# A change to a kernel

A Trainium2 kernel in raw Bass. Each change is traced through the code before it is run; then its result is given, and at the end why.

## The inputs

The reference program's inputs, by name, type and shape:

~~~text
x: float32 [2, 512, 1024]
ctx_4096: float32 [2, 1024, 1024]
g_xattn: float32 [1]
g_ffn: float32 [1]
L0_xattn_x1_scale: float32 [1]
L0_xattn_x1_zp: float32 [1]
L0_xattn_x2_scale: float32 [1]
L0_xattn_x2_zp: float32 [1]
L0_ffn_router_w: float32 [1024, 16]
L0_ffn_router_b: float32 [16]
L0_ffn_router_bias: float32 [16]
L0_ffn_ew1: float32 [16, 1024, 256]
L0_ffn_eb1: float32 [16, 256]
L0_ffn_ew2: float32 [16, 1024, 256]
L0_ffn_eb2: float32 [16, 256]
L0_ffn_ew3: float32 [16, 256, 1024]
L0_ffn_eb3: float32 [16, 1024]
L0_ffn_sw1: float32 [1024, 512]
L0_ffn_sb1: float32 [512]
L0_ffn_sw2: float32 [1024, 512]
L0_ffn_sb2: float32 [512]
L0_ffn_sw3: float32 [512, 1024]
L0_ffn_sb3: float32 [1024]
~~~

## The kernel

This version passes the check below. Parts that the changes do not touch are left out, as marked.

~~~python
import concourse.bass as bass
from concourse import mybir
from contextlib import ExitStack
F32, F16, I32, I16 = mybir.dt.float32, mybir.dt.float16, mybir.dt.int32, mybir.dt.int16
ALU = mybir.AluOpType
ACT = mybir.ActivationFunctionType
AX = mybir.AxisListType.X
P = 128
B, S, D = 2, 512, 1024
KC = D // P
NT = B * S // P
TB = NT // B
E, INTER = 16, 256
GROUPS = 4
SI = 2 * INTER
SC = SI // P
HC = INTER // P
TOPK = 2
SLOTS = TOPK
XLINKS = 3 + NT
QMAX = 255.0
HALF = 128.0
XS = 16.0
WS = 16.0
HS = 0.25
UPS = XS * WS
# ... lines 27 to 29 left out
def build(nc, x, ctx_in, g_xattn, g_ffn, x1_scale, x1_zp, x2_scale, x2_zp, router_w, router_b, router_bias,
# ... lines 31 to 35 left out
    with es:
        def sb(name, shape, dt):
            return es.enter_context(nc.sbuf_tensor(name, shape, dt))
        sems = {}
        def sem(name):
            sems[name] = es.enter_context(nc.semaphore(name))
            return sems[name]
        X = sb("X", [P, NT, D], F32)
# ... lines 44 to 46 left out
        rows = sb("rows", [P, 2, D], F32)
        areaQ = sb("areaQ", [P, 3072], F32)
        wrow = sb("wrow", [P, 2, 2 * D], F16)
        areaW = sb("areaW", [P, 8192], F32)
        SW3 = sb("SW3", [P, 2, SC, D], F16)
# ... lines 52 to 58 left out
        XT = view(areaT, 0, 8192, F16, "p (h k t) -> p h k t", h=2, k=KC)
        Q2 = view(area2, 0, 4096, F16, "p (k n) -> p k n", k=KC)
        Q1T = view(areaQ, 0, 2048, F16, "p (j k t) -> p j k t", j=TB, k=KC)
        QB = view(areaQ, 2048, 1024, F16, "p (a n) -> p a n", a=2)
        CTX0 = view(areaT, 0, 8192, F32, "p (k n) -> p k n", k=KC)
        SW = view(areaW, 0, 8192, F16, "p (h c k n) -> p h c k n", h=2, c=2 * SC, k=KC)
        HT = view(areaH, 0, 2048, F16, "p (h c t) -> p h c t", h=2, c=SC)
        W12F = ring[:, :, :].rearrange("p a n -> p (a n)").rearrange("p (k n) -> p k n", k=KC)
        W3F = [ring[:, 2 * j:2 * j + 2, :] for j in range(SLOTS)]
        W12S = [view(a, 0, 4096, F16, "p (h k n) -> p h k n", h=2, k=KC) for a in (area2, areaW)]
        W3S = [view(areaW, 4096 + 2048 * j, 2048, F16, "p (h c n) -> p h c n", h=2, c=HC) for j in range(SLOTS)]
        W3X = view(areaW, 0, 2048, F16, "p (h c n) -> p h c n", h=2, c=HC)
        HX = view(areaW, 2048, 2048, F16, "p (h c t) -> p h c t", h=2, c=HC)
# ... lines 72 to 81 stand in the diff
        RW = sb("RW", [P, KC, 2, E], F16)
        rb = sb("rb", [P, 2, E], F32)
        sbT = sb("sbT", [P, 2, SC], F32)
        sc6 = sb("sc6", [P, 8], F32)
        sc1 = sb("sc1", [6, 1], F32)
        scx = sb("scx", [6, P], F32)
        cf = sb("cf", [P, 16], F32)
        stats = sb("stats", [P, NT, 12], F32)
        mv = sb("mv", [P, NT, 2], F32)
        lnA = sb("lnA", [P, NT], F32)
        lnB = sb("lnB", [P, NT], F32)
# ... lines 93 to 97 left out
        idh = sb("idh", [P, P], F16)
        onesh = sb("onesh", [P, P], F16)
# ... lines 100 to 108 left out
        PS = es.enter_context(nc.psum_tensor("PS", [P, 8, 512], F32))
        def bank16(b):
            return PS[:, b, :].bitcast(F16).rearrange("p (k t) -> p k t", k=KC)
# ... lines 112 to 127 left out
        seen = small(E // 2, dt=F16)
        m16 = small(E)
        CE, spread = lg, t1
        sA = small(8 + E)
        sB = small(8 + E)
        GR = view(areaQ, 1024, 2048, F32, "p (j b t) -> p j b t", j=SLOTS, b=B)
# ... lines 134 to 139 stand in the diff
        DN_BANK = (6, 0, 2, 4, 6, 0, 2, 4)
        WROW = [wrow[:, i % 2, :] for i in range(NT)]
        for q in range(2):
            WROW[2 + q] = SW3[:, 0, 2 * q:2 * q + 2, :].rearrange("p a n -> p (a n)")
            WROW[TB + 2 + q] = ring[:, q, :].bitcast(F16)
        x_in = [sem(f"x_in{i}") for i in range(NT)]
        ring_in = [sem(f"ring_in{i}") for i in range(4)]
        c0_in = [sem(f"c0_in{i}") for i in range(KC)]
        small_in, bias_in = sem("small_in"), sem("bias_in")
        sc_wide, sc_T, sc_rdy = sem("sc_wide"), sem("sc_T"), sem("sc_rdy")
        consts, ident_rdy, v_chain = sem("consts"), sem("ident_rdy"), sem("v_chain")
# ... lines 151 to 158 stand in the diff
        r1_done = sem("r1_done")
        at_done, at_read = sem("at_done"), sem("at_read")
        ln_xs, ln_hi, ln_lo = sem("ln_xs"), sem("ln_hi"), sem("ln_lo")
        tk_T, tk_hi, tk_lo = sem("tk_T"), sem("tk_hi"), sem("tk_lo")
        rw_hi, rw_lo = sem("rw_hi"), sem("rw_lo")
        su_done, su_silu, su_hf, su_hi, su_lo = sem("su_done"), sem("su_silu"), sem("su_hf"), sem("su_hi"), sem("su_lo")
        sd_done, sd_read = sem("sd_done"), sem("sd_read")
        lg_done, lg_read, lg_sub, lg_exp = sem("lg_done"), sem("lg_read"), sem("lg_sub"), sem("lg_exp")
        m_rdy, cnt_done, el_rdy = sem("m_rdy"), sem("cnt_done"), sem("el_rdy")
        gate_rdy, gate_T, gateT_rdy, gd_out, g_in = sem("gate_rdy"), sem("gate_T"), sem("gateT_rdy"), sem("gd_out"), sem("g_in")
        s3_in, b3_in, eb_in = sem("s3_in"), sem("b3_in"), [sem("eb_in0"), sem("eb_in1")]
        w12_in, w12_hi, w12_lo = [sem(f"w12_in{q}") for q in range(4)], sem("w12_hi"), sem("w12_lo")
        w3_in, w3_hi, w3_lo = [sem("w3_in0"), sem("w3_in1")], sem("w3_hi"), sem("w3_lo")
        eu_done, eu_silu, eu_gated = sem("eu_done"), sem("eu_silu"), sem("eu_gated")
        eu_hf, eu_hi, eu_lo = sem("eu_hf"), sem("eu_hi"), sem("eu_lo")
        dn_done, y_rdy, y_out, rows_fin = sem("dn_done"), sem("y_rdy"), sem("y_out"), sem("rows_fin")
        further, x_chain = sem("further"), sem("x_chain")
        xw_in, xw_hi, xw_lo = [sem(f"xw_in{q}") for q in range(4)], sem("xw_hi"), sem("xw_lo")
        xw3_in, xw3_hi, xw3_lo = sem("xw3_in"), sem("xw3_hi"), sem("xw3_lo")
        xb_in, xg_rdy, xg_T, xgT_rdy = sem("xb_in"), sem("xg_rdy"), sem("xg_T"), sem("xgT_rdy")
        xgd_out, xg_in = sem("xgd_out"), sem("xg_in")
        xu_done, xu_silu, xu_gated = sem("xu_done"), sem("xu_silu"), sem("xu_gated")
        xu_hf, xu_hi, xu_lo = sem("xu_hf"), sem("xu_hi"), sem("xu_lo")
        xd_done, xd_read = sem("xd_done"), sem("xd_read")
        block = es.enter_context(nc.Block())
        CHUNKS = ([("sw", 0, c) for c in range(2 * SC)] + [("ctx", 1, k) for k in range(KC)]
# ... lines 185 to 191 left out
        def consumed(r):
            kind, b, k = CHUNKS[r]
            if kind == "ctx":
                return c_int, b * KC + k + 1
            if kind == "sw":
                return lo_done(k)
            return sw_lo, SW3_LO + k + 1
        def chosen(eng):
            eng.wait_ge(el_rdy, 1)
# ... lines 201 to 210 stand in the diff
                    sp.wait_ge(*consumed(r - 4))
                if kind == "sw":
                    w = sw1 if k % 2 == 0 else sw2
                    sp.dma_start(ring[:, r % 4, :].rearrange("p (k n) -> p k n", k=KC),
                                 w.rearrange("(k p) n -> p k n", p=P)[:, :, (k // 2) * P:(k // 2 + 1) * P])\
                        .then_inc(ring_in[r % 4], 16)
                    return
                rs = slice(k * P, (k + 1) * P)
                src = ctx_in[b, rs, :] if kind == "ctx" else sw3[rs, :]
# ... lines 220 to 227 stand in the diff
            sp.dma_start(rb[:, 1, :], router_bias.partition_broadcast(P)).then_inc(bias_in, 16)
            sp.dma_start(RW32[:, :, :], router_w.rearrange("(k p) e -> p k e", p=P)).then_inc(bias_in, 16)
            def turn_q1(i):
                sp.wait_ge(x_q, i + 1)
                if i == TB:
                    sp.wait_ge(at_done, TB)
                sp.dma_start_transpose(Q1T[:, i % TB, :, :], QB[:, i % 2, :]).then_inc(q1t_in[i % 2], 16)
            def turn_tokens(i):
                sp.wait_ge(ln_hi, i + 1)
                sp.wait_ge(ln_lo, i + 1)
# ... lines 238 to 315 left out
            for i in range(NT):
                if i < NT - 1:
                    sp.wait_ge(y_rdy, 2 * i + 2)
                    sp.dma_start(out_rows[i * P:(i + 1) * P, :], X[:, i, :]).then_inc(y_out, 16)
                    continue
                for h in range(2):
                    hs = slice(h * 512, (h + 1) * 512)
                    sp.wait_ge(y_rdy, 2 * i + h + 1)
                    sp.dma_start(out_rows[i * P:(i + 1) * P, hs], X[:, i, hs]).then_inc(y_out, 16)
            sp.wait_ge(y_out, 16 * (NT + 1))
        @block.gpsimd
        def _(pool):
            nc.gpsimd.memset(idf[:, :], 0.0).then_inc(consts, 1)
            pool.wait_ge(consts, 1)
            nc.gpsimd.affine_select(out=idf[:, :], in_=idf[:, :], compare_op=ALU.not_equal, fill=1.0, base=0,
                                    pattern=[[-1, P]], channel_multiplier=1).then_inc(ident_rdy, 1)
            nc.gpsimd.memset(idh[:, :], 0.0).then_inc(consts, 1)
            nc.gpsimd.memset(mhalf[:, :], -0.5).then_inc(consts, 1)
            nc.gpsimd.memset(onesh[:, :], 1.0).then_inc(consts, 1)
            pool.wait_ge(consts, 4)
            nc.gpsimd.affine_select(out=idh[:, :], in_=idh[:, :], compare_op=ALU.not_equal, fill=1.0, base=0,
                                    pattern=[[-1, P]], channel_multiplier=1).then_inc(ident_rdy, 1)
            nc.gpsimd.iota(iota[:, :], pattern=[[1, 32]], base=0, channel_multiplier=0,
                           allow_small_or_imprecise_dtypes=True).then_inc(consts, 1)
            nc.gpsimd.iota(desc[:, :], pattern=[[-1, E]], base=E, channel_multiplier=0,
                           allow_small_or_imprecise_dtypes=True).then_inc(consts, 1)
            def rstd(lo, n, tiles):
                pool.wait_ge(mv_rdy, tiles)
                nc.gpsimd.tensor_tensor(lnR[:, lo:lo + n], lnV[:, lo:lo + n], mhalf[:, 0:n], ALU.pow)\
# ... lines 345 to 356 stand in the diff
                pool.wait_ge(g_in, 16)
                pool.wait_ge(eu_silu, u + 1)
                nc.gpsimd.tensor_tensor(SA[:, u % 2, :], SA[:, u % 2, :], GR[:, j, b, :], ALU.mult).then_inc(eu_gated, 1)
            for u in range(8):
# ... lines 361 to 371 left out
        def _(act):
            scalars = (x1_scale, x1_zp, x2_scale, x2_zp, g_xattn, g_ffn)
            for n in range(len(scalars)):
                act.dma_start(sc1[n:n + 1, 0:1], scalars[n].rearrange("(a n) -> a n", a=1)).then_inc(small_in, 16)
            act.wait_ge(consts, 4)
            nc.scalar.activation(cf[:, 13:14], mhalf[:, 0:1], ACT.Silu)
# ... lines 378 to 384 stand in the diff
                                     scale=lnA[:, i:i + 1]).then_inc(x_int, 1)
            def quant_ctx(b, k):
                n = b * KC + k
                if b:
                    arrived(act, RING_AT["ctx", b, k])
                    src = ring[:, RING_AT["ctx", b, k] % 4, :]
                else:
                    act.wait_ge(c0_in[k], 16)
                    src = CTX0[:, k, :]
                if n >= 2:
                    act.wait_ge(q2_rdy, n - 1)
                nc.scalar.activation(QI[:, n % 2, :], src, ACT.Relu, bias=cf[:, 12:13],
                                     scale=cf[:, 2:3]).then_inc(c_int, 1)
            def hi_chunk(kind, k):
                r = RING_AT[kind, 0, k]
                arrived(act, r)
                if kind == "sw":
                    dst = SW[:, 0, k, :, :].rearrange("p k n -> p (k n)")
                else:
                    dst = SW3[:, 0, k, :]
# ... lines 405 to 423 stand in the diff
            def tk_lo_evac(i):
                act.wait_ge(tk_T, 2 * i + 2)
                nc.scalar.activation(XT[:, 1, :, i * P:(i + 1) * P], bank16(1), ACT.Copy).then_inc(tk_lo, 1)
            def su_silu_of(u):
# ... lines 428 to 430 left out
                nc.scalar.activation(SA[:, u % 2, :], PS[:, SU_BANK[u], :], ACT.Silu,
                                     bias=sbT[:, 0, u % SC:u % SC + 1], scale=1.0 / UPS).then_inc(su_silu, 1)
            def su_hi_of(u):
                act.wait_ge(su_hf, u + 1)
                if u == SC:
                    act.wait_ge(sd_done, TB)
                nc.scalar.activation(HT[:, 0, u % SC, :], SA[:, u % 2, :], ACT.Copy, scale=HS / UPS).then_inc(su_hi, 1)
            def small_work():
# ... lines 439 to 455 stand in the diff
                ln_rows(i)
                tk_hi_evac(i)
                tk_lo_evac(i)
                if i >= 2:
                    hi_chunk("sw", i + 2)
            for c in range(6, 8):
                hi_chunk("sw", c)
# ... lines 463 to 471 left out
            for k in range(4):
                quant_ctx(1, k)
            su_silu_of(2)
            quant_ctx(1, 4)
            quant_ctx(1, 5)
            su_hi_of(2)
# ... lines 478 to 483 stand in the diff
            su_hi_of(3)
            hi_chunk("sw3", 2)
            hi_chunk("sw3", 3)
# ... lines 487 to 490 left out
            def split_up_quarter(signal, count, got, j, q):
                act.wait_ge(signal, count)
                ks = slice(2 * q, 2 * q + 2)
                nc.scalar.activation(W12S[j][:, 0, ks, :], W12F[:, ks, :], ACT.Copy, scale=WS).then_inc(got, 1)
            def eu_silu_of(u):
# ... lines 496 to 503 left out
                nc.scalar.activation(SA[:, u % 2, :], PS[:, EU_BANK[u], :], ACT.Silu, bias=ebc[:, j, 0, u % 2:u % 2 + 1],
                                     scale=1.0 / UPS).then_inc(eu_silu, 1)
            def eu_hi_of(u):
                j, b, c = u // 4, u // 2 % 2, u % 2
                act.wait_ge(eu_hf, u + 1)
                nc.scalar.activation(HE[b][:, 0, j * HC + c, :], SA[:, u % 2, :], ACT.Copy, scale=HS / UPS)\
# ... lines 510 to 531 left out
            with act.If(n > SLOTS):
                act.wait_ge(eu_done, 8)
                with act.Fori(SLOTS, n) as a:
# ... lines 535 to 540 left out
                    for u in range(4):
                        act.wait_ge(xu_done, 4 * a - 8 + u + 1)
                        nc.scalar.activation(SA[:, u % 2, :], PS[:, 4 + 2 * (u % 2), :], ACT.Silu,
                                             bias=ebc[:, SLOTS, 0, u % 2:u % 2 + 1], scale=1.0 / UPS).then_inc(xu_silu, 1)
                        act.wait_ge(xu_hf, 4 * a - 8 + u + 1)
                        nc.scalar.activation(HX[:, 0, u % 2, u // 2 * S:(u // 2 + 1) * S], SA[:, u % 2, :], ACT.Copy,
                                             scale=HS / UPS).then_inc(xu_hi, 1)
# ... lines 548 to 553 left out
        def _(dve):
            chain = [0]
            def link(ins):
                chain[0] += 1
                ins.then_inc(v_chain, 1)
                dve.wait_ge(v_chain, chain[0])
            v = nc.vector
            norms = [0]
            def bn(i):
                for h in range(2):
                    ins = v.bn_stats(stats[:, i, 6 * h:6 * h + 6], X[:, i, h * 512:(h + 1) * 512])
                link(ins)
                link(v.bn_aggr(mv[:, i, :], stats[:, i, :]))
                v.tensor_scalar(lnV[:, i:i + 1], mv[:, i, 1:2], EPS, None, ALU.add).then_inc(mv_rdy, 1)
            def coefs(lo, n, scale_ap, scale, off_ap):
                sl = slice(lo, lo + n)
                norms[0] += 1
                dve.wait_ge(rstd_rdy, norms[0])
                link(v.tensor_scalar(lnA[:, sl], lnR[:, sl], scale_ap if scale_ap is not None else scale, None, ALU.mult))
                ins = v.scalar_tensor_tensor(lnB[:, sl], mv[:, sl, 0], -1.0, lnA[:, sl], ALU.mult, ALU.mult)
                if off_ap is None:
                    ins.then_inc(coef2, 1)
                    return
                link(ins)
                v.tensor_scalar(lnB[:, sl], lnB[:, sl], off_ap, None, ALU.add).then_inc(coef1, 1)
            def clamp_x(i):
                dve.wait_ge(x_int, i + 1)
                if i >= 2:
                    dve.wait_ge(q1_T, min(i - 1, TB))
                if i >= TB + 2:
                    dve.wait_ge(q1t_in[i % 2], 16)
                v.tensor_scalar(QB[:, i % 2, :], QI[:, 2 + i % 2, :], QMAX, -HALF, ALU.min, ALU.add).then_inc(x_q, 1)
            def evac_q1(i):
                dve.wait_ge(q1_T, i + 1)
                v.tensor_copy(Q1T[:, i, :, :], bank16(2 + i % 2)).then_inc(q1_rdy, 1)
            def clamp_ctx(b, k):
                dve.wait_ge(c_int, b * KC + k + 1)
# ... lines 591 to 597 stand in the diff
                if k == KC - 1:
                    ins.then_inc(s2_rdy, 1)
                else:
                    link(ins)
            def lo_chunk(kind, k):
                r = RING_AT[kind, 0, k]
                dve.wait_ge(sw_hi, (k if kind == "sw" else 2 * SC + k) + 1)
                if kind == "sw":
                    lo, hi = (SW[:, h, k, :, :].rearrange("p k n -> p (k n)") for h in (1, 0))
                else:
                    lo, hi = SW3[:, 1, k, :], SW3[:, 0, k, :]
                v.scalar_tensor_tensor(lo, ring[:, r % 4, :], WS, hi, ALU.mult, ALU.subtract).then_inc(sw_lo, 1)
            def row_terms(b):
                dve.wait_ge(r1_done, b + 1)
                v.tensor_scalar(r1[:, b * TB:(b + 1) * TB], PS[:, 3, 0:TB], cf[:, 7:8], cf[:, 6:7], ALU.mult, ALU.add)\
                    .then_inc(r1_rdy, 1)
            def shared_biases():
# ... lines 615 to 622 stand in the diff
                    .then_inc(at_read, 1)
                dve.wait_ge(at_read, i + 1)
            def ln2_lo(i):
                dve.wait_ge(ln_xs, i + 1)
                dve.wait_ge(ln_hi, i + 1)
                v.tensor_tensor(WROW[i][:, D:2 * D], rows[:, i % 2, :], WROW[i][:, 0:D], ALU.subtract)\
                    .then_inc(ln_lo, 1)
            def su_gate(u):
                dve.wait_ge(su_silu, u + 1)
                v.scalar_tensor_tensor(SA[:, u % 2, :], PS[:, SU_BANK[u] + 1, :], sbT[:, 1, u % SC:u % SC + 1],
                                       SA[:, u % 2, :], ALU.add, ALU.mult).then_inc(su_hf, 1)
            def su_low(u):
                dve.wait_ge(su_hi, u + 1)
                v.scalar_tensor_tensor(HT[:, 1, u % SC, :], SA[:, u % 2, :], HS / UPS, HT[:, 0, u % SC, :], ALU.mult,
                                       ALU.subtract).then_inc(su_lo, 1)
# ... lines 638 to 640 left out
            def sd_evac(i):
                dve.wait_ge(sd_done, i + 1)
                pb = SD_BANK[i]
                Xi = X[:, i, :].rearrange("p (h n) -> p h n", h=2)
                v.scalar_tensor_tensor(Xi, PS[:, pb:pb + 2, :], cf[:, 11:12], Xi, ALU.mult, ALU.add)\
# ... lines 646 to 721 left out
            def low_down(j):
                for q in range(HC):
                    dve.wait_ge(w3_hi, HC * j + q + 1)
                    v.scalar_tensor_tensor(W3S[j][:, 1, q, :], W3F[j][:, q, :], WS, W3S[j][:, 0, q, :], ALU.mult,
                                           ALU.subtract).then_inc(w3_lo, 1)
            def eu_gate(u):
                j = u // 4
                dve.wait_ge(eu_gated, u + 1)
                v.scalar_tensor_tensor(SA[:, u % 2, :], PS[:, EU_BANK[u] + 1, :], ebu[:, j, u % 2:u % 2 + 1],
                                       SA[:, u % 2, :], ALU.add, ALU.mult).then_inc(eu_hf, 1)
            def eu_low(u):
                j, b, c = u // 4, u // 2 % 2, u % 2
                dve.wait_ge(eu_hi, u + 1)
                v.scalar_tensor_tensor(HE[b][:, 1, j * HC + c, :], SA[:, u % 2, :], HS / UPS, HE[b][:, 0, j * HC + c, :],
                                       ALU.mult, ALU.subtract).then_inc(eu_lo, 1)
            def shared_row():
                dve.wait_ge(s3_in, 16)
                link(v.tensor_scalar(S3, S3, cf[:, 1:2], None, ALU.mult))
            def finish_rows(i):
                dve.wait_ge(ln_hi, i + 1)
                dve.wait_ge(b3_in, 32)
                link(v.scalar_tensor_tensor(X[:, i, :], X[:, i, :], r1[:, i:i + 1], S3, ALU.add, ALU.add))
                link(v.scalar_tensor_tensor(X[:, i, :], B3[0], tgate[:, 0, i:i + 1], X[:, i, :], ALU.mult, ALU.add))
                v.scalar_tensor_tensor(X[:, i, :], B3[1], tgate[:, 1, i:i + 1], X[:, i, :], ALU.mult, ALU.add)\
                    .then_inc(rows_fin, 1)
            def tile_out(i):
                pb = DN_BANK[i]
                for h in range(2):
                    hs = slice(h * 512, (h + 1) * 512)
                    dve.wait_ge(dn_done, 2 * i + h + 1)
                    v.scalar_tensor_tensor(X[:, i, hs], PS[:, pb + h, :], cf[:, 11:12], X[:, i, hs], ALU.mult, ALU.add)\
                        .then_inc(y_rdy, 1)
            dve.wait_ge(x_in[0], 16)
            bn(0)
            dve.wait_ge(small_in, 96)
            v.tensor_copy(scx[:, :], sc1[:, 0:1].to_broadcast([6, P])).then_inc(sc_wide, 1)
# ... lines 758 to 825 stand in the diff
            coefs(TB, 2, cf[:, 3:4], None, sc6[:, 1:2])
            for i in range(TB + 2, NT):
                dve.wait_ge(x_in[i], 16)
                bn(i)
            su_gate(0)
            lo_chunk("sw", 6)
            coefs(TB + 2, 2, cf[:, 3:4], None, sc6[:, 1:2])
            lo_chunk("sw", 7)
            clamp_x(TB)
            clamp_x(TB + 1)
# ... lines 836 to 838 left out
            clamp_ctx(1, 0)
            clamp_x(TB + 2)
            clamp_ctx(1, 1)
            clamp_x(TB + 3)
            for k in range(2, 4):
                clamp_ctx(1, k)
            su_gate(2)
            for k in range(4, 6):
                clamp_ctx(1, k)
            su_low(2)
            for k in range(6, KC):
                clamp_ctx(1, k)
# ... lines 851 to 892 left out
            with dve.If(n > SLOTS):
                with dve.Fori(SLOTS, n) as a:
# ... lines 895 to 906 left out
                    for u in range(4):
                        dve.wait_ge(xu_gated, 4 * a - 8 + u + 1)
                        v.scalar_tensor_tensor(SA[:, u % 2, :], PS[:, 5 + 2 * (u % 2), :], ebu[:, SLOTS, u % 2:u % 2 + 1],
                                               SA[:, u % 2, :], ALU.add, ALU.mult).then_inc(xu_hf, 1)
                        dve.wait_ge(xu_hi, 4 * a - 8 + u + 1)
                        ts = slice(u // 2 * S, (u // 2 + 1) * S)
                        v.scalar_tensor_tensor(HX[:, 1, u % 2, ts], SA[:, u % 2, :], HS / UPS, HX[:, 0, u % 2, ts], ALU.mult,
                                               ALU.subtract).then_inc(xu_lo, 1)
                    for q in range(HC):
                        dve.wait_ge(xw3_hi, 2 * a - 4 + q + 1)
                        v.scalar_tensor_tensor(W3X[:, 1, q, :], W3F[0][:, q, :], WS, W3X[:, 0, q, :], ALU.mult,
                                               ALU.subtract).then_inc(xw3_lo, 1)
                    for i in range(NT):
                        Xi = X[:, i, :].rearrange("p (h n) -> p h n", h=2)
                        dve.wait_ge(xd_done, 8 * a - 16 + i + 1)
                        linked(v.scalar_tensor_tensor(Xi, PS[:, 2 * (i % 2):2 * (i % 2) + 2, :], cf[:, 11:12], Xi, ALU.mult,
                                                      ALU.add))
                        v.scalar_tensor_tensor(X[:, i, :], B3[1], tgate[:, SLOTS, i:i + 1], X[:, i, :], ALU.mult, ALU.add)\
# ... lines 925 to 930 left out
        def _(pe):
            mm = nc.tensor.matmul
            pe.wait_ge(ident_rdy, 1)
            pe.wait_ge(sc_wide, 1)
            nc.tensor.transpose(PS[:, 3, 16:22], scx[:, :], idf[0:6, 0:6]).then_inc(sc_T, 1)
            pe.wait_ge(ident_rdy, 2)
            def transpose_q1(i):
                pe.wait_ge(x_q, i + 1)
                if i >= 2:
                    pe.wait_ge(q1_rdy, i - 1)
                if i == 1:
                    pe.wait_ge(sc_rdy, 1)
                for k in range(KC):
                    last = nc.tensor.transpose(bank16(2 + i % 2)[:, k, :], QB[:, i % 2, k * P:(k + 1) * P], idh[:, :])
# ... lines 945 to 958 stand in the diff
                else:
                    for j in range(2):
                        pe.wait_ge(q1t_in[j], 32)
                    pe.wait_ge(at_read, TB)
                for j in range(TB):
                    for k in range(KC):
                        last = mm(PS[:, 3, j:j + 1], Q1T[:, j, k, :], onesh[:, 0:1], start=(k == 0), stop=(k == KC - 1))
                last.then_inc(r1_done, 1)
            def bias_columns():
                pe.wait_ge(sbr_in, 32)
                nc.tensor.transpose(PS[:, 3, 8:16], sbr[:, :], idf[0:8, 0:8]).then_inc(sb_T, 1)
            def transpose_tokens(i):
# ... lines 971 to 975 left out
                for k in range(KC):
                    last = nc.tensor.transpose(bank16(0)[:, k, :], WROW[i][:, k * P:(k + 1) * P], idh[:, :])
                last.then_inc(tk_T, 1)
                pe.wait_ge(ln_lo, i + 1)
                if i:
                    pe.wait_ge(tk_lo, i)
                for k in range(KC):
                    last = nc.tensor.transpose(bank16(1)[:, k, :], WROW[i][:, D + k * P:D + (k + 1) * P], idh[:, :])
                last.then_inc(tk_T, 1)
            def shared_up(half, c, w, lo=0, hi=S):
                tk = slice(half * S + lo, half * S + hi)
                if half == 0 or c == 3:
                    pe.wait_ge(su_hf, half * SC + (c - 1 if half == 0 else 1))
                if half == 0:
                    pe.wait_ge(*lo_done(2 * c + w))
                for k in range(KC):
                    for n, (wp, xp) in enumerate(((0, 0), (0, 1), (1, 0))):
                        last = mm(PS[:, SU_BANK[half * SC + c] + w, lo:hi], SW[:, wp, 2 * c + w, k, :],
# ... lines 994 to 996 left out
            def first_blocks(i):
# ... lines 998 to 1010 left out
                for c in range(2):
                    for w in range(2):
                        pe.wait_ge(*lo_done(2 * c + w))
                        for k in range(KC):
                            last = mm(PS[:, 4 + 2 * c + w, tk], SW[:, 1, 2 * c + w, k, :], XT[:, 0, k, tk], start=False,
                                      stop=(k == KC - 1))
                    if i == TB - 1:
                        last.then_inc(su_done, 1)
            def shared_down(tile):
                pb, i = SD_BANK[tile], tile % TB
                for h in range(2):
                    hs = slice(h * 512, (h + 1) * 512)
                    for c in range(SC):
                        for n, (hp, wp) in enumerate(((0, 0), (1, 0), (0, 1))):
                            last = mm(PS[:, pb + h, :], HT[:, hp, c, i * P:(i + 1) * P], SW3[:, wp, c, hs],
                                      start=(c == 0 and n == 0), stop=(c == SC - 1 and n == 2))
                last.then_inc(sd_done, 1)
            def router(i):
                o = PS[:, 7, i * 2 * E:(i + 1) * 2 * E]
                for k in range(KC):
                    mm(o, XT[:, 0, k, i * P:(i + 1) * P], RW[:, k, :, :].rearrange("p h e -> p (h e)"),
                       start=(k == 0), stop=False)
                    last = mm(o[:, 0:E], XT[:, 1, k, i * P:(i + 1) * P], RW[:, k, 0, :], start=False,
# ... lines 1034 to 1075 stand in the diff
                first_blocks(i)
            for c in range(2, SC):
                for w in range(2):
# ... lines 1079 to 1096 stand in the diff
                pe.wait_ge(at_read, TB + (1, 2, 3, 1)[i])
                if i == 3:
                    pe.wait_ge(sd_read, 1)
# ... lines 1100 to 1113 left out
            mm(PS[:, 1, 0:E], onesh[:, :], seen, start=True, stop=True).then_inc(cnt_done, 1)
# ... lines 1115 to 1117 left out
            nc.tensor.transpose(PS[0:SLOTS * NT, 1, P:2 * P], gate[:, 0:SLOTS, :].rearrange("p j t -> p (j t)"), idf[:, :])\
# ... lines 1119 to 1122 left out
            def expert_up(u):
                j, b, c = u // 4, u // 2 % 2, u % 2
                if u == 0:
                    pe.wait_ge(su_hf, SC + 3)
                elif u == 1:
                    pe.wait_ge(gateT_rdy, 1)
                elif u == 2:
                    pe.wait_ge(su_hf, SC + 2)
# ... lines 1131 to 1134 left out
                for w in range(2):
                    cs = slice(w * INTER + c * P, w * INTER + (c + 1) * P)
                    for k in range(KC):
                        if k % 2 == 0 and u % 4 == 0 and w == 0:
                            pe.wait_ge(w12_lo, 4 * j + k // 2 + 1)
                        for n, (wp, xp) in enumerate(((0, 0), (0, 1), (1, 0))):
                            last = mm(PS[:, EU_BANK[u] + w, :], W12S[j][:, wp, k, cs], XT[:, xp, k, b * S:(b + 1) * S],
# ... lines 1142 to 1146 left out
            with pe.If(n > SLOTS):
                pe.wait_ge(eu_hf, 8)
                with pe.Fori(SLOTS, n) as a:
# ... lines 1150 to 1152 left out
                    for u in range(4):
                        if u >= 2:
                            pe.wait_ge(xu_hf, 4 * a - 8 + u - 1)
                        for w in range(2):
                            cs = slice(w * INTER + u % 2 * P, w * INTER + (u % 2 + 1) * P)
                            for k in range(KC):
                                for m, (wp, xp) in enumerate(((0, 0), (0, 1), (1, 0))):
                                    last = mm(PS[:, 4 + 2 * (u % 2) + w, :], W12S[0][:, wp, k, cs],
# ... lines 1161 to 1166 left out
                    for i in range(NT):
                        if i >= 2:
                            pe.wait_ge(xd_read, 8 * a - 16 + i - 1)
                        for h in range(2):
                            for c in range(HC):
                                for m, (hp, wp) in enumerate(((0, 0), (1, 0), (0, 1))):
                                    last = mm(PS[:, 2 * (i % 2) + h, :], HX[:, hp, c, i * P:(i + 1) * P],
# ... lines 1174 to 1177 left out
            def tile_down(i):
# ... lines 1179 to 1186 left out
                for h in range(2):
# ... lines 1188 to 1191 left out
                    for s, (ht, q, w3, c) in enumerate(parts):
                        for m, (hp, wp) in enumerate(((0, 0), (1, 0), (0, 1))):
                            last = mm(PS[:, DN_BANK[i] + h, :], ht[:, hp, q, ts], w3[:, wp, c, hs],
# ... lines 1195 to 1221 left out
~~~

## The check

Each version is built for the chip and then run in the instruction-level simulator with its race detector on. The run must end, and the outputs must be finite and agree with the reference within bounds. A version can fail by a data race, a semaphore race, a deadlock, NaN or inf, wrong values, a read of memory that it has not written, or a refusal by the build. The simulator fills memory that was never written with NaN and refuses most reads of bytes that still belong to an earlier tile.

## Change 1, to the kernel above

~~~diff
--- before.py
+++ after.py
@@ -72,10 +72,10 @@
         S3 = wrow[:, 0, :].bitcast(F32)
         QI = sb("QI", [P, 4, D], I16)
         S2 = sb("S2", [P, D], F16)
-        C1 = sb("C1", [P, 2, P], F16)
         sbr = sb("sbr", [8, P], F32)
         B3b = sb("B3b", [P, D], F32)
         B3 = [wrow[:, 1, :].bitcast(F32), B3b[:, :]]
+        CROW = B3b
         ebc = sb("ebc", [P, SLOTS + 1, 2, HC], F32)
         ebu = sb("ebu", [P, SLOTS + 1, HC], F32)
         RW32 = sb("RW32", [P, KC, E], F32)
@@ -134,6 +134,7 @@
         HE = [a[:, :, :].rearrange("p a n -> p (a n)").bitcast(F16).rearrange("p (h q t) -> p h q t", h=2, q=2 * HC)
               for a in (rows, QI)]
         AT_BANK = (0, 4, 6, 2, 0, 2, 4, 6)
+        CROW_BANK = (6, 4)
         SD_BANK = (0, 2, 4, 0)
         SU_BANK = (4, 6, 4, 6, 4, 2, 6, 4)
         EU_BANK = (6, 0, 2, 4, 6, 0, 2, 4)
@@ -151,8 +152,9 @@
         coef1, tanh_rdy, mv_rdy, rstd_rdy = sem("coef1"), sem("tanh_rdy"), sem("mv_rdy"), sem("rstd_rdy")
         var_eps = sem("var_eps")
         x_int, x_q, q1_T, q1_rdy = sem("x_int"), sem("x_q"), sem("q1_T"), sem("q1_rdy")
-        c_int, q2_rdy, s2_rdy, c1_rdy = sem("c_int"), sem("q2_rdy"), sem("s2_rdy"), sem("c1_rdy")
-        r1_rdy, x_r1, coef2 = sem("r1_rdy"), sem("x_r1"), sem("coef2")
+        c_int, q2_rdy, s2_rdy, crow_done = sem("c_int"), sem("q2_rdy"), sem("s2_rdy"), sem("crow_done")
+        r1_rdy, coef2, row_coef = sem("r1_rdy"), sem("coef2"), sem("row_coef")
+        crow_rdy, x0_row, x_row = sem("crow_rdy"), sem("x0_row"), sem("x_row")
         q1t_in, xt_in = [sem("q1t_in0"), sem("q1t_in1")], [sem(f"xt_in{i}") for i in range(TB)]
         sw_hi, sw_lo = sem("sw_hi"), sem("sw_lo")
         sbr_in, sb_T, sbT_rdy = sem("sbr_in"), sem("sb_T"), sem("sbT_rdy")
@@ -201,10 +203,22 @@
             return eng.value_load(nexp[0:1, 0:1], min_val=TOPK, max_val=E)
         @block.sync
         def _(sp):
-            for i in range(TB):
+            def load_tile(i):
                 sp.dma_start(X[:, i, :], x_t[i]).then_inc(x_in[i], 16)
-            for k in range(KC):
+            def load_ctx0(k):
                 sp.dma_start(CTX0[:, k, :], ctx_in[0, k * P:(k + 1) * P, :]).then_inc(c0_in[k], 16)
+            load_tile(0)
+            load_ctx0(0)
+            load_tile(1)
+            for k in range(1, 5):
+                load_ctx0(k)
+            load_tile(2)
+            load_ctx0(5)
+            load_ctx0(6)
+            load_tile(3)
+            load_ctx0(7)
+            sp.dma_start(sbr[0:SC, :], sb1.rearrange("(c p) -> c p", p=P)).then_inc(sbr_in, 16)
+            sp.dma_start(sbr[SC:2 * SC, :], sb2.rearrange("(c p) -> c p", p=P)).then_inc(sbr_in, 16)
             def load_chunk(r):
                 kind, b, k = CHUNKS[r]
                 if r >= 4:
@@ -220,8 +234,6 @@
                 sp.dma_start(ring[:, r % 4, :], src).then_inc(ring_in[r % 4], 16)
             for r in range(4):
                 load_chunk(r)
-            sp.dma_start(sbr[0:SC, :], sb1.rearrange("(c p) -> c p", p=P)).then_inc(sbr_in, 16)
-            sp.dma_start(sbr[SC:2 * SC, :], sb2.rearrange("(c p) -> c p", p=P)).then_inc(sbr_in, 16)
             for i in range(TB, NT):
                 sp.dma_start(X[:, i, :], x_t[i]).then_inc(x_in[i], 16)
             sp.dma_start(rb[:, 0, :], router_b.partition_broadcast(P)).then_inc(bias_in, 16)
@@ -345,12 +357,29 @@
                     .then_inc(rstd_rdy, 1)
             rstd(0, 1, 1)
             rstd(1, 1, 2)
-            rstd(2, 2, TB)
-            for i in range(TB):
+            def add_column_row(i):
+                pool.wait_ge(crow_rdy, i // TB + 1)
+                nc.gpsimd.tensor_tensor(X[:, i, :], X[:, i, :], CROW[:, :], ALU.add).then_inc(x_row, 1)
+            rstd(2, 1, 3)
+            rstd(3, 1, TB)
+            pool.wait_ge(x_int, TB)
+            add_column_row(1)
+            rstd(0, 1, TB + 1)
+            add_column_row(2)
+            rstd(1, 1, TB + 2)
+            add_column_row(3)
+            for i in range(2, TB):
                 rstd(i, 1, TB + i + 1)
             rstd(TB, 2, 2 * TB + 2)
             rstd(TB + 2, 2, 3 * TB)
-            for i in range(TB, NT):
+            pool.wait_ge(x_int, NT)
+            add_column_row(TB)
+            add_column_row(TB + 1)
+            rstd(TB, 1, 3 * TB + 1)
+            add_column_row(TB + 2)
+            rstd(TB + 1, 1, 3 * TB + 2)
+            add_column_row(TB + 3)
+            for i in range(TB + 2, NT):
                 rstd(i, 1, 2 * TB + i + 1)
             def gate_unit(u):
                 j, b = u // 4, u // 2 % 2
@@ -378,7 +407,7 @@
             act.wait_ge(sc_rdy, 1)
             nc.scalar.activation(cf[:, 0:2], sc6[:, 4:6], ACT.Tanh).then_inc(tanh_rdy, 1)
             def quant_x(i):
-                act.wait_ge(coef1, (1, 2, 3, 3, 4, 4, 5, 5)[i])
+                act.wait_ge(coef1, (1, 2, 3, 4, 5, 5, 6, 6)[i])
                 if i >= 2:
                     act.wait_ge(x_q, i - 1)
                 nc.scalar.activation(QI[:, 2 + i % 2, :], X[:, i, :], ACT.Relu, bias=lnB[:, i:i + 1],
@@ -405,19 +434,26 @@
                 nc.scalar.activation(dst, ring[:, r % 4, :], ACT.Copy, scale=WS).then_inc(sw_hi, 1)
             def ln_rows(i):
                 act.wait_ge(coef2, i + 1)
-                if i >= 2:
-                    act.wait_ge(ln_lo, i - 1)
-                nc.scalar.activation(rows[:, i % 2, :], X[:, i, :], ACT.Identity, bias=lnB[:, i:i + 1],
-                                     scale=lnA[:, i:i + 1]).then_inc(ln_xs, 1)
                 if i in (TB, TB + 1):
                     act.wait_ge(tk_T, 2 * TB)
                 if i >= TB + 2:
                     act.wait_ge(sw_lo, SW3_LO + SC)
                 nc.scalar.activation(WROW[i][:, 0:D], X[:, i, :], ACT.Identity, bias=lnB[:, i:i + 1],
                                      scale=lnA[:, i:i + 1]).then_inc(ln_hi, 1)
-            def evac_q1(i):
-                act.wait_ge(q1_T, i + 1)
-                nc.scalar.activation(Q1T[:, i, :, :], bank16(2 + i % 2), ACT.Copy).then_inc(q1_rdy, 1)
+                if i >= 2:
+                    act.wait_ge(ln_lo, i - 1)
+                nc.scalar.activation(rows[:, i % 2, :], X[:, i, :], ACT.Identity, bias=lnB[:, i:i + 1],
+                                     scale=lnA[:, i:i + 1]).then_inc(ln_xs, 1)
+            def column_row(b):
+                pb = CROW_BANK[b]
+                act.wait_ge(crow_done, b + 1)
+                act.wait_ge(row_coef, 1)
+                if b == 0:
+                    act.wait_ge(x0_row, 1)
+                else:
+                    act.wait_ge(x_row, TB - 1)
+                nc.scalar.activation(CROW[:, :].rearrange("p (h n) -> p h n", h=2), PS[:, pb:pb + 2, :], ACT.Copy,
+                                     scale=cf[:, 10:11]).then_inc(crow_rdy, 1)
             def tk_hi_evac(i):
                 act.wait_ge(tk_T, 2 * i + 1)
                 nc.scalar.activation(XT[:, 0, :, i * P:(i + 1) * P], bank16(0), ACT.Copy).then_inc(tk_hi, 1)
@@ -439,17 +475,17 @@
                 act.wait_ge(bias_in, 16 * 3)
                 nc.scalar.activation(RW[:, :, 0, :], RW32[:, :, :], ACT.Copy, scale=WS).then_inc(rw_hi, 1)
             act.wait_ge(tanh_rdy, 2)
+            quant_ctx(0, 0)
             quant_x(0)
-            quant_ctx(0, 0)
+            quant_ctx(0, 1)
             quant_x(1)
-            evac_q1(0)
-            quant_ctx(0, 1)
-            evac_q1(1)
+            for k in range(2, 6):
+                quant_ctx(0, k)
             quant_x(2)
-            quant_ctx(0, 2)
+            quant_ctx(0, 6)
+            quant_ctx(0, 7)
             quant_x(3)
-            for k in range(3, KC):
-                quant_ctx(0, k)
+            column_row(0)
             for c in range(4):
                 hi_chunk("sw", c)
             for i in range(TB):
@@ -478,6 +514,7 @@
             quant_ctx(1, 6)
             quant_ctx(1, 7)
             act.wait_ge(tk_T, 2 * TB)
+            column_row(1)
             su_silu_of(3)
             hi_chunk("sw3", 0)
             hi_chunk("sw3", 1)
@@ -591,7 +628,9 @@
                 if b and k == 0:
                     dve.wait_ge(at_done, TB)
                 v.tensor_scalar(Q2[:, k, :], QI[:, k % 2, :], QMAX, -HALF, ALU.min, ALU.add).then_inc(q2_rdy, 1)
-                dve.wait_ge(q2_rdy, b * KC + k + 1)
+                if b == 0:
+                    return
+                dve.wait_ge(q2_rdy, KC + k + 1)
                 if k == 0:
                     return
                 ins = v.tensor_tensor(S2[:, :], Q2[:, 0, :] if k == 1 else S2[:, :], Q2[:, k, :], ALU.add)
@@ -615,8 +654,18 @@
                 dve.wait_ge(sb_T, 1)
                 v.tensor_copy(sbT[:, 0, :], PS[:, 3, 8:8 + SC]).then_inc(sbT_rdy, 1)
                 v.tensor_scalar(sbT[:, 1, :], PS[:, 3, 8 + SC:8 + 2 * SC], UPS, None, ALU.mult).then_inc(sbT_rdy, 1)
+            def first_tile_row():
+                pb = CROW_BANK[0]
+                dve.wait_ge(crow_done, 1)
+                dve.wait_ge(x_int, 1)
+                X0 = X[:, 0, :].rearrange("p (h n) -> p h n", h=2)
+                v.scalar_tensor_tensor(X0, PS[:, pb:pb + 2, :], cf[:, 10:11], X0, ALU.mult, ALU.add).then_inc(x0_row, 1)
             def attend(i):
                 dve.wait_ge(at_done, i + 1)
+                if i == 0:
+                    dve.wait_ge(x0_row, 1)
+                else:
+                    dve.wait_ge(x_row, i)
                 pb = AT_BANK[i]
                 v.scalar_tensor_tensor(X[:, i, :].rearrange("p (h n) -> p h n", h=2), PS[:, pb:pb + 2, :], cf[:, 4:5],
                                        X[:, i, :].rearrange("p (h n) -> p h n", h=2), ALU.mult, ALU.add)\
@@ -758,68 +807,70 @@
             dve.wait_ge(sc_T, 1)
             v.tensor_copy(sc6[:, 0:6], PS[:, 3, 16:22]).then_inc(sc_rdy, 1)
             dve.wait_ge(sc_rdy, 1)
+            link(v.reciprocal(cf[:, 2:3], sc6[:, 2:3]))
+            v.tensor_copy(cf[:, 12:13], sc6[:, 3:4]).then_inc(tanh_rdy, 1)
             link(v.reciprocal(cf[:, 3:4], sc6[:, 0:1]))
             coefs(0, 1, cf[:, 3:4], None, sc6[:, 1:2])
-            link(v.reciprocal(cf[:, 2:3], sc6[:, 2:3]))
-            v.tensor_copy(cf[:, 12:13], sc6[:, 3:4]).then_inc(tanh_rdy, 1)
             dve.wait_ge(x_in[1], 16)
             bn(1)
+            clamp_ctx(0, 0)
             clamp_x(0)
             coefs(1, 1, cf[:, 3:4], None, sc6[:, 1:2])
+            evac_q1(0)
+            clamp_ctx(0, 1)
+            clamp_x(1)
+            link(v.tensor_scalar(cf[:, 8:9], sc6[:, 1:2], -1.0, HALF, ALU.mult, ALU.add))
+            clamp_ctx(0, 2)
+            evac_q1(1)
             dve.wait_ge(x_in[2], 16)
             bn(2)
-            clamp_ctx(0, 0)
-            clamp_x(1)
+            clamp_ctx(0, 3)
+            clamp_ctx(0, 4)
+            coefs(2, 1, cf[:, 3:4], None, sc6[:, 1:2])
+            dve.wait_ge(tanh_rdy, 2)
+            link(v.tensor_scalar(cf[:, 4:5], cf[:, 0:1], sc6[:, 0:1], sc6[:, 2:3], ALU.mult, ALU.mult))
+            v.tensor_scalar(cf[:, 10:11], cf[:, 4:5], cf[:, 8:9], None, ALU.mult).then_inc(row_coef, 1)
+            dve.wait_ge(row_coef, 1)
+            clamp_ctx(0, 5)
             dve.wait_ge(x_in[3], 16)
             bn(3)
-            clamp_ctx(0, 1)
-            coefs(2, 2, cf[:, 3:4], None, sc6[:, 1:2])
-            link(v.tensor_scalar(cf[:, 8:9], sc6[:, 1:2], -1.0, HALF, ALU.mult, ALU.add))
-            dve.wait_ge(consts, 6)
-            link(v.tensor_scalar(C1[:, 0, :], onesh[:, :], cf[:, 8:9], None, ALU.mult))
-            v.scalar_tensor_tensor(C1[:, 1, :], onesh[:, :], cf[:, 8:9], C1[:, 0, :], ALU.mult, ALU.subtract)\
-                .then_inc(c1_rdy, 1)
             clamp_x(2)
-            clamp_ctx(0, 2)
+            clamp_ctx(0, 6)
+            coefs(3, 1, cf[:, 3:4], None, sc6[:, 1:2])
             evac_q1(2)
+            clamp_ctx(0, 7)
             clamp_x(3)
-            clamp_ctx(0, 3)
+            first_tile_row()
             evac_q1(3)
-            clamp_ctx(0, 4)
-            clamp_ctx(0, 5)
-            dve.wait_ge(tanh_rdy, 2)
-            link(v.tensor_scalar(cf[:, 4:5], cf[:, 0:1], sc6[:, 0:1], sc6[:, 2:3], ALU.mult, ALU.mult))
-            clamp_ctx(0, 6)
+            attend(0)
+            bn(0)
             link(v.tensor_scalar(cf[:, 9:10], sc6[:, 3:4], -1.0, HALF, ALU.mult, ALU.add))
             link(v.tensor_scalar(cf[:, 7:8], cf[:, 4:5], cf[:, 9:10], None, ALU.mult))
             link(v.tensor_scalar(cf[:, 6:7], cf[:, 7:8], cf[:, 8:9], float(D), ALU.mult, ALU.mult))
             row_terms(0)
             shared_biases()
-            clamp_ctx(0, 7)
-            attend(0)
-            bn(0)
+            coefs(0, 1, None, XS, None)
             attend(1)
-            coefs(0, 1, None, XS, None)
-            bn(1)
             lo_chunk("sw", 0)
             ln2_lo(0)
+            bn(1)
+            lo_chunk("sw", 1)
+            lo_chunk("sw", 2)
             coefs(1, 1, None, XS, None)
+            lo_chunk("sw", 3)
             attend(2)
-            lo_chunk("sw", 1)
             bn(2)
             ln2_lo(1)
-            lo_chunk("sw", 2)
             coefs(2, 1, None, XS, None)
-            lo_chunk("sw", 3)
             attend(3)
+            bn(3)
             ln2_lo(2)
-            bn(3)
             link(v.tensor_scalar(cf[:, 11:12], cf[:, 1:2], 1.0 / DNS, None, ALU.mult))
             coefs(3, 1, None, XS, None)
+            lo_chunk("sw", 4)
+            ln2_lo(3)
             dve.wait_ge(x_in[TB], 16)
             bn(TB)
-            ln2_lo(3)
-            lo_chunk("sw", 4)
             dve.wait_ge(x_in[TB + 1], 16)
             bn(TB + 1)
             lo_chunk("sw", 5)
@@ -945,14 +996,20 @@
                 last.then_inc(q1_T, 1)
             def products(i, k):
                 for h in range(2):
-                    mm(PS[:, AT_BANK[i] + h, :], Q1T[:, i % TB, k, :], Q2[:, k, h * 512:(h + 1) * 512],
-                       start=(k == 0), stop=False)
-            def column_sums(i):
+                    last = mm(PS[:, AT_BANK[i] + h, :], Q1T[:, i % TB, k, :], Q2[:, k, h * 512:(h + 1) * 512],
+                              start=(k == 0), stop=(k == KC - 1))
+                if k == KC - 1:
+                    last.then_inc(at_done, 1)
+            def column_sums(k):
                 for h in range(2):
-                    for n in range(2):
-                        last = mm(PS[:, AT_BANK[i] + h, :], C1[:, n, :], S2[:, h * 512:(h + 1) * 512], start=False,
-                                  stop=(n == 1))
-                last.then_inc(at_done, 1)
+                    last = mm(PS[:, CROW_BANK[0] + h, :], onesh[:, :], Q2[:, k, h * 512:(h + 1) * 512],
+                              start=(k == 0), stop=(k == KC - 1))
+                if k == KC - 1:
+                    last.then_inc(crow_done, 1)
+            def column_row():
+                for h in range(2):
+                    last = mm(PS[:, CROW_BANK[1] + h, :], onesh[:, :], S2[:, h * 512:(h + 1) * 512], start=True, stop=True)
+                last.then_inc(crow_done, 1)
             def row_sums(b):
                 if b == 0:
                     pe.wait_ge(q1_rdy, TB)
@@ -1034,42 +1091,50 @@
                               stop=(k == KC - 1))
                 if i == NT - 1:
                     last.then_inc(lg_done, 1)
+            pe.wait_ge(consts, 4)
             transpose_q1(0)
+            pe.wait_ge(q2_rdy, 1)
+            column_sums(0)
+            pe.wait_ge(q1_rdy, 1)
+            products(0, 0)
+            pe.wait_ge(q2_rdy, 2)
+            column_sums(1)
+            products(0, 1)
             transpose_q1(1)
-            pe.wait_ge(q1_rdy, 1)
-            for k in range(2):
+            pe.wait_ge(q2_rdy, 3)
+            column_sums(2)
+            products(0, 2)
+            pe.wait_ge(q1_rdy, 2)
+            for k in range(3):
+                products(1, k)
+            for k in range(3, 6):
                 pe.wait_ge(q2_rdy, k + 1)
+                column_sums(k)
                 products(0, k)
-            pe.wait_ge(q1_rdy, 2)
-            for k in range(2):
                 products(1, k)
             transpose_q1(2)
-            pe.wait_ge(q2_rdy, 3)
-            products(0, 2)
-            products(1, 2)
+            for k in range(6, KC):
+                pe.wait_ge(q2_rdy, k + 1)
+                column_sums(k)
+                products(0, k)
+                products(1, k)
             transpose_q1(3)
             pe.wait_ge(q1_rdy, 3)
-            for k in range(3):
+            pe.wait_ge(crow_rdy, 1)
+            for k in range(4):
                 products(2, k)
-            for k in range(3, KC):
-                pe.wait_ge(q2_rdy, k + 1)
-                for i in range(TB - 1):
-                    products(i, k)
-                if k == 4:
-                    pe.wait_ge(q1_rdy, TB)
-                    bias_columns()
-                if k == 5:
-                    row_sums(0)
-            pe.wait_ge(c1_rdy, 1)
-            pe.wait_ge(s2_rdy, 1)
-            for i in range(TB - 1):
-                column_sums(i)
+            pe.wait_ge(q1_rdy, TB)
+            bias_columns()
+            row_sums(0)
+            for k in range(4, KC):
+                products(2, k)
             pe.wait_ge(r1_rdy, 1)
             pe.wait_ge(sbT_rdy, 2)
-            for k in range(KC):
+            for k in range(4):
                 products(TB - 1, k)
-            column_sums(TB - 1)
             transpose_tokens(0)
+            for k in range(4, KC):
+                products(TB - 1, k)
             for i in range(TB):
                 pe.wait_ge(tk_hi, i + 1)
                 pe.wait_ge(tk_lo, i + 1)
@@ -1079,18 +1144,21 @@
                     shared_up(0, c, w)
             row_sums(1)
             pe.wait_ge(q2_rdy, 2 * KC)
-            pe.wait_ge(s2_rdy, 2)
+            pe.wait_ge(s2_rdy, 1)
+            pe.wait_ge(su_hf, 3)
+            column_row()
             for i in range(TB, NT):
                 if i == TB:
                     pe.wait_ge(tk_hi, TB)
                     pe.wait_ge(tk_lo, TB)
                 if i == TB + 1:
                     pe.wait_ge(r1_rdy, B)
-                if i >= TB + 2:
-                    pe.wait_ge(su_hf, i - TB + 1)
+                if i == TB + 2:
+                    pe.wait_ge(crow_rdy, 2)
+                if i == TB + 3:
+                    pe.wait_ge(su_hf, SC)
                 for k in range(KC):
                     products(i, k)
-                column_sums(i)
             pe.wait_ge(su_lo, SC)
             pe.wait_ge(sw_lo, SW3_LO + SC)
             for i in range(TB):
~~~

### Trace

1. Hunks in order.
- Allocations: `C1` goes; `CROW = B3b` (SBUF, [P, D] fp32).
- Banks: `CROW_BANK = (6, 4)`, so banks 6-7, then 4-5.
- Semaphores: `c1_rdy` and `x_r1` go; `crow_done`, `row_coef`, `crow_rdy`, `x0_row`, `x_row` come.
- Sync: input loads interleaved, `sbr` loads moved up.
- GpSimd: `add_column_row`, with the `rstd` calls split.
- ACT: `coef1` table, `ln_rows` order, `column_row` added, `evac_q1` removed, main order changed.
- DVE: `clamp_ctx` sums S2 only for b=1; `first_tile_row`; `attend` waits; main order; `cf[:, 10:11]`.
- PE: `products` signals `at_done`; `column_sums`, `column_row` and the orders change; new waits before batch 1 products.

2. Is the arithmetic the same? Before, C1 (cf8 split in two) times S2 went into the attention bank, and `attend` multiplied it by cf4. Now `onesh.T @ Q2[k]` summed over k=0..7 gives the same column sum on every partition. The scale `cf[:, 10:11]` = cf4*cf8. Tile 0 gets it from `first_tile_row`, the others from CROW. Batch 1 uses S2, at most 8*128 = 1024 in magnitude, exact in fp16. Same value.

3. Start of the chip-side chain. DVE: cf2, cf12 (`tanh_rdy`), cf3, `coefs(0)`, bn(1). ACT waits `tanh_rdy` 2, then quant_ctx(0,0), which reads cf2 (linked before the increment) and cf12. `onesh` is first read after `pe.wait_ge(consts, 4)`: the four memsets are the only increments that can reach 4, since both iotas follow `pool.wait_ge(consts, 4)`. Closed.

4. Does the batch 0 interleave deadlock? ACT: c0, x0 (coef1 1), c1, x1 (coef1 2), c2..c5 (q2_rdy 1..4), x2 (coef1 3, x_q 1), c6, c7 (q2_rdy 5, 6), x3 (coef1 4, x_q 2). DVE: c0, x0, coefs1, evac0, c1, x1, c2, evac1, c3, c4, coefs2, c5, x2, c6, coefs3, evac2, c7, x3. Middle trip: evac1 needs q1_T 2. PE reaches `transpose_q1(1)` after q2_rdy 2, q1_rdy 1 and x_q 2, all earlier on DVE. evac2 needs q1_T 3, which follows q2_rdy 6 (c5) and x_q 3. c7 needs quant c7, which needs q2_rdy 6. All supplied earlier. Coef1 values are 1, 2, 3, 4, then 5 and 6 for the two pairs, as in `(1, 2, 3, 4, 5, 5, 6, 6)`.

5. GpSimd counts. `mv_rdy`: bn(0..3) first = 1..4; post-attention bn(0..3) = 5..8; first bn(4..7) = 9..12; last 13..16. Calls to rstd wait 1, 2, 3, 4, 5, 6, then TB+i+1 = 7, 8, then 10, 12, 13, 14, then 2*TB+i+1 = 15, 16. DVE `norms` takes them in the same order. No mismatch.

6. PSUM banks, batch 0. Column sums 6-7, products(0) 0-1, products(1) 4-5, transposes 2 and 3. products(2) needs 6-7: PE waits `crow_rdy` 1, incremented by ACT's read, which itself waits `x0_row` from DVE's read. So DVE and ACT reads of 6-7 do not overlap, and PE writes after both. The Trainium skill's PSUM page makes overlap in one bank × quadrant an error; the chain excludes it. Each `start` clears only its own bank; no other open group sits there. products(3) in 2-3 waits `r1_rdy` 1 and `sbT_rdy` 2, the last readers of bank 3; evac of 2 is covered by `q1_rdy` TB.

7. Circle around `crow_rdy` 1? DVE `first_tile_row` needs crow_done 1, which PE gives after q2_rdy 8 with no wait on crow_rdy. ACT follows x0_row; PE then goes on; DVE evac3, attend(0) (at_done 1, given at `products(0, 7)`), bn(0), row_terms(0) (r1_done 1, after crow_rdy 1). Closed.

8. Token phase. coefs(0) needs rstd 5: GpSimd has x_int 4, crow_rdy 1, mv_rdy 5. attend(1): at_done 2, x_row 1. lo_chunk 0..3 need sw_hi 1..4, all issued by ACT before ln_rows(0). PE `transpose_tokens(0)` needs ln_lo 1; DVE `ln2_lo(0)` precedes attend(2) and attend(3), so `products(3, 4..7)` after it is not waited on early. attend(3) wants at_done 4. lo_chunk 4 needs ACT's hi_chunk 4, which follows tk_lo_evac(2), needing ln_lo 3: `ln2_lo(2)` is earlier. No cycle in printed lines.

9. Data orders on X. X[1] is added in place by GpSimd. Earlier readers: quant_x (x_int TB) and bn (mv_rdy up to 4). Next DVE access: `attend(i)` waits `x_row` >= i. Adds occur in order 1, 2, 3, 4, 5, 6, 7, so the i-th add is tile i, and attend(4) waits 4, attend(7) waits 7. Tile 0: DVE read-modify-write followed by attend's own wait on x0_row, which the Trainium skill's VectorE page calls for between dependent DVE ops. Batch 1: `x_int` NT and mv_rdy 12 precede.

10. `ln_rows` now signals `ln_hi` before the second read of X for `rows`. `finish_rows` waits only `ln_hi` before writing X: is this a race? It also waits `b3_in` 32. The loading lines are left out, but the expert biases need the chosen experts, and the router needs XT's low half for every tile: for tiles 0 to 3 `tk_lo` follows tk_T, ln_lo, for tiles 4 to 7 `turn_tokens` waits `ln_lo`, and `ln2_lo` waits `ln_xs`. sd_evac(i), the earlier writer, follows shared_down, whose hidden units came from XT low halves of that batch, again after ln_xs. Closed. The hi write for i=2, 3 goes to SW3 slots nobody else uses; for 4, 5 `tk_T` 8 implies ln_lo 4; for 6, 7 the sw_lo wait stays.

11. CROW reuse. Batch 1 write waits `x_row` 3, all batch 0 adds. B3b's expert bias load comes after expert choice, which follows attend(7), which waits x_row 7. Every CROW read is over.

12. Batch 1 column row in 4-5. SU_BANK[2]=4; `su_hf` 3 follows silu(2) and gate(2), last readers. ACT gives silu(2) and quant_ctx(1,7) before column_row(1); DVE gives gate(2) before the last clamps. s2_rdy is now incremented once, matching wait 1. Removing the q2_rdy self-wait for b=0 leaves no same-engine reader. PE i=6 (banks 4-5) waits crow_rdy 2; i=7 (6-7) waits su_hf 4. ACT's column_row(1) precedes su_silu_of(3); PE has already issued shared_up(0,3), whose wait is su_hf 2. No circle.

13. Batch 1 DVE tail is left out. GpSimd needs mv_rdy 13 before add 6 and 14 before add 7. A tail with bn(4) before attend(6) and bn(5) before attend(7) serves it. That part stays unseen.

14. Operand legality. `column_row` reads two PSUM banks on ACT and writes SBUF with a [P,1] scale, an operand the Trainium skill's ScalarE page allows; whether Copy takes it in the builder is not stated. GpSimd touches only SBUF. `first_tile_row` has one PSUM tensor input. SBUF shrinks.

15. Weighing: every printed chain closes. The riskiest new access is ACT's second `CROW` write and the in-place adds, closed by `act.wait_ge(x_row, TB - 1)` and `dve.wait_ge(x_row, i)`. What remains is the unseen tail and the Copy scale. The forecast is a pass.

Verdict before the run: it passes the check (chance of passing: 86 in 100).

### Result

The version passed the check. It also gave the right result on a Trainium2 chip.

## Why change 1 passed

A near version failed with a data race:

~~~text
PsumBankConflict: PSUM bank conflict (core 0): DVE READ(PS) and the earlier PE WRITE(PS) both use PSUM bank 3, partitions 0-31, and nothing orders them: the earlier instruction is PE instruction #122 and engine DVE is only synchronized with PE instructions through #121.
Prior Instruction I-1835 :  PE Matmult wait:S[sbr_in]>=32 out=[dt.float32@PS_set+1544:[[4096, 128], [1, 8]]] in=[dt.float32@idf_set:[[128, 8], [1, 8]], dt.float32@sbr_set:[[128, 8], [1, 128]]] start_tensor_calc=True stop_tensor_calc=True is_transpose=True tile_size=(32, 128) tile_position=(0, 0)  update:S[sb_T]++1
[cut]
~~~

From that version to this one:

~~~diff
--- before.py
+++ after.py
@@ -1124,6 +1124,7 @@
             for k in range(4):
                 products(2, k)
+            pe.wait_ge(q1_rdy, TB)
+            bias_columns()
             row_sums(0)
-            bias_columns()
             for k in range(4, KC):
                 products(2, k)
~~~

The delicate place is PSUM bank 3, which holds the transposed Q1 tile 3, the row sums in columns 0 to 3 and the bias columns in 8 to 15. PE runs `pe.wait_ge(q1_rdy, TB)`, `bias_columns()`, `row_sums(0)`. The wait keeps the bias transpose off the bank until DVE's `evac_q1(3)` has read it. The order makes `r1_done`, incremented by the last row-sum matmul, cover the earlier transpose too. `row_terms(0)` waits `r1_done` before reading `PS[:, 3, 0:TB]`, and `shared_biases()` follows it on DVE. PE next writes bank 3 after `r1_rdy` 1 and `sbT_rdy` 2.

The near version issued `row_sums(0)` first. DVE could pass `r1_done` while the bias transpose still wrote the bank. The message gives that write as PE #122, output offset 1544 = 3*512 + 8, with DVE synchronized only through #121. DVE's read is not printed in full, but it is the one in `row_terms(0)`: the reads in `shared_biases()` wait `sb_T`, which #122 itself increments, and #122 is behind the `q1_rdy` wait in `row_sums(0)`, which `evac_q1(3)` meets.

Disjoint columns do not help. The Trainium skill's PSUM page makes the bank × quadrant the unit of collision, and the message applies a bank rule. The kernel before the change also issued the bias columns first (`k == 4`, then `k == 5`). The near version on the chip: not run.

The trace in hindsight. The forecast was right. Steps 6 and 7 decided the bank and cycle questions, but neither tested the order of `bias_columns()` against `row_sums(0)`; step 6 closed bank 3 only for its next writer, `products(3)`.

Step 10 is false: "SW3 slots nobody else uses". `hi_chunk("sw3", k)` later writes `SW3[:, 0, k, :]`, the bytes of `WROW[2]` and `WROW[3]`, behind `act.wait_ge(tk_T, 2 * TB)`.

Steps 10, 11 and 13 rested partly on left-out lines: the `b3_in` loads, the B3b load and the batch 1 DVE tail. The pass settles that the builder takes `ACT.Copy` with a [P,1] scale, and that the tail does not deadlock in this run.

To carry over. When PE writes sharing one PSUM bank × quadrant are reordered, check for each reader on another engine that a wait its engine has passed by then covers the last such write that does not itself wait for the reader, even where the columns are disjoint.
